# A change to a kernel

A Trainium2 kernel in raw Bass. Each change is traced through the code before it is run; then its result is given, and at the end why.

## The inputs

From the reference program:

~~~python
kernel_name = 'mk_flamingo_gated_d1_seqx_r4_ca9f71'
~~~

The reference program's inputs, by name, type and shape:

~~~text
x: float32 [4, 512, 256]
ctx_512: float32 [4, 1601, 128]
g_xattn: float32 [1]
g_ffn: float32 [1]
L0_xattn_Wk: float32 [256, 256]
L0_xattn_bk: float32 [256]
L0_xattn_Wq: float32 [256, 256]
L0_xattn_bq: float32 [256]
L0_xattn_Wv: float32 [256, 256]
L0_xattn_bv: float32 [256]
L0_xattn_Wck: float32 [128, 256]
L0_xattn_bck: float32 [256]
L0_xattn_Wcq: float32 [256, 256]
L0_xattn_bcq: float32 [256]
L0_xattn_Wcv: float32 [128, 256]
L0_xattn_bcv: float32 [256]
L0_xattn_Wp: float32 [256, 256]
L0_xattn_bp: float32 [256]
L0_ffn_sg: float32 [704, 256]
L0_ffn_su: float32 [704, 256]
L0_ffn_sd: float32 [256, 704]
L0_ffn_rg: float32 [7, 704, 256]
L0_ffn_ru: float32 [7, 704, 256]
L0_ffn_rd: float32 [7, 256, 704]
L0_ffn_wr: float32 [7, 256]
L0_ffn_rb: float32 [7]
~~~

## The kernel

This version passes the check below. Parts that the changes do not touch are left out, as marked.

~~~python
from contextlib import ExitStack
import numpy as np
import concourse.bass as bass
from concourse import mybir
F32 = mybir.dt.float32
BF16 = mybir.dt.bfloat16
U32 = mybir.dt.uint32
ACT = mybir.ActivationFunctionType
ALU = mybir.AluOpType
AX_X = mybir.AxisListType.X
P = 128
B, T, C = 4, 512, 256
TC, CC = 1601, 128
H, D = 16, 16
NB = 4
NS = NB + 2
NU = B * H
TT = T // P
NT = B * TT
# ... lines 20 to 22 left out
NE, I = 7, 704
# ... lines 24 to 26 left out
CUTS = [(c * CH + i, min(P, CH - i)) for c in range(2) for i in range(0, CH, P)]
IT = len(CUTS)
# ... lines 29 to 32 left out
NTOK = B * T
# ... lines 34 to 42 left out
MROWS = 2
# ... lines 44 to 47 left out
MAX_PIECES = [("cross", qt, j) for qt in range(TT) for j in range(NCH)] + [("tail",), ("pair",), ("self", 2), ("self", 3)]
NMAX = len(MAX_PIECES)
X, Y = True, False
GROUPS = [[(X, 0, 0), (X, 1, 512)], [(X, 2, 0), (Y, 0, 512)], [(X, 3, 0), (X, 4, 512)], [(X, 5, 0), (Y, 1, 512)],
          [(X, 6, 0), (X, 7, 512)], [(X, 8, 0), (Y, 2, 512), (Y, 3, 768)], [(X, 9, 0), (X, 10, 512)],
          [(X, 11, 0), (X, 12, 512)]]
BUFFER = [0, 1, 2, 3, 4, 5, 2, 3]
BUF_AT = [0, 1024, 2048, 3072, 4096, 5120]
# ... lines 56 to 62 left out
REST_CUTS = [(0, 172), (172, 342), (342, T)]
MASKED = [(0, 1), (1, 3), (2, 5), (3, 5)]
WHERE = {(c, kt): BUF_AT[BUFFER[g]] + c0 for g, grp in enumerate(GROUPS) for c, kt, c0 in grp}
NR = 4
# ... lines 67 to 73 stand in the diff
def schedule():
# ... lines 75 to 102 stand in the diff
        step(u, u % NR, u > 0, True, True)
    with eng.Fori(0, TURNS) as i:
        for h in range(GH):
            step(i * GH + (BEGUN + h), (BEGUN + h) % NR, True, True, True, i, h)
    for u in range(GH * TURNS + BEGUN, NU):
        step(u, u % NR, True, u + 1 < NU, u + 2 < NU)
# ... lines 109 to 114 left out
def program(nc, a):
    ctx = ExitStack()
    with ctx:
        def sb(name, shape, dt=F32):
            return ctx.enter_context(nc.sbuf_tensor(name, shape, dt))
        def sem(name):
            return ctx.enter_context(nc.semaphore(name))
        q_parts = nc.dram_tensor("q_parts", (NU, D, 3, 2 * T), BF16, kind="Internal").ap()
        k_parts = nc.dram_tensor("k_parts", (NU, D, 3, T + TC), BF16, kind="Internal").ap()
        o_parts = nc.dram_tensor("o_parts", (NU, P, T), F32, kind="Internal").ap()
        recip_rows = nc.dram_tensor("recip_rows", (NGRP, 2, GH, T), F32, kind="Internal").ap()
        xn_rows = nc.dram_tensor("xn_rows", (NTOK, C), F32, kind="Internal").ap()
        ps = ctx.enter_context(nc.psum_tensor("ps", [P, 7, 512], F32))
        ps7 = ctx.enter_context(nc.psum_tensor("ps7", [P, 512], F32))
        x = sb("x", [P, NT, C])
        xnT = sb("xnT", [P, B, 2, T])
        yT = xnT[:, :, :, :].rearrange("p b k t -> p (b k) t")
        shared = sb("shared", [P, NT * C])
        xn = shared[:, :].rearrange("p (t c) -> p t c", t=NT)
# ... lines 134 to 145 left out
        identb = sb("identb", [P, P], BF16)
# ... lines 147 to 153 left out
        wp = sb("wp", [P, 2, C])
        bqk = sb("bqk", [P, 4, 2])
        bv = sb("bv", [P, 3, C])
        gates = sb("gates", [P, 2])
        tg = sb("tg", [P, 2])
        wr = sb("wr", [P, 2, NE])
        rb = sb("rb", [P, E8])
        desc = sb("desc", [P, E8])
        st = sb("st", [P, NT, 6])
        mv = sb("mv", [P, NT, 2])
        sd = sb("sd", [P, NT])
        rs = sb("rs", [P, NT])
        work = sb("work", [P, 3 * 1024])
# ... lines 167 to 169 left out
        kst = [region("kst")[:, r * KSIZE:(r + 1) * KSIZE] for r in range(NR - 1)]
        qst = [region("qst")[:, r * QSIZE:(r + 1) * QSIZE] for r in range(NR - 1)]
        kst.append(shared[:, 0:KSIZE])
        qst.append(shared[:, KSIZE:KSIZE + QSIZE])
        kst = [k.bitcast(BF16) for k in kst]
        qst = [q.bitcast(BF16).rearrange("p (i t) -> p i t", i=2) for q in qst]
        vst = region("vst").rearrange("p (r t w) -> p r t w", r=VR, t=VT)
# ... lines 177 to 183 stand in the diff
        den = work[:, 0:4 * DW].rearrange("p (q t) -> p q t", q=4)
        recip = work[:, 4 * DW:6 * DW].rearrange("p (s t) -> p s t", s=2)
        cross_recip, self_recip, self_num = [work[:, i * T:(i + 1) * T] for i in (3, 4, 5)]
        cross_num = [shared[:, 6 * T:7 * T], shared[:, 7 * T:8 * T]]
        wr_cols = sb("wr_cols", [P, 2, VW])
        router = sb("router", [P, 4 * NT * E8])
# ... lines 190 to 193 left out
        m1 = sb("m1", [P, NT])
        m2 = sb("m2", [P, NT])
        km = sb("km", [P, NT])
        e2 = sb("e2", [P, NT])
        rd = sb("rd", [P, NT])
        weight = sb("weight", [P, TOP, NT])
        tile_expert = sb("tile_expert", [P, NSLOT], U32)
        slot_table = sb("slot_table", [P, NSLOT, 2], U32)
# ... lines 202 to 215 left out
        before, ones, slot_of, bounds, below, tile_no, tile_begin, token_no, spare_row = [
            rconst[:, c0:c1] for c0, c1 in ROUTE_AT]
# ... lines 218 to 235 left out
        table = rt(NSLOT)
        empty = rt(NSLOT)
        result_at = rt(NSLOT)
        back = rt(NSLOT)
# ... lines 240 to 248 stand in the diff
        gate_s = work[:, 4 * P:4 * P + I].rearrange("p (c i) -> p c i", c=2)
# ... lines 250 to 259 stand in the diff
        scr = [S[f"scr{i}"] for i in range(NS)]
        stack = [S[f"stack{i}"] for i in range(NR)]
        sequence = [S["x_first"], S["seq1"], S["seq2"], S["seq3"]]
        gathered = [S["gathered0"], S["gathered1"]]
# ... lines 264 to 269 stand in the diff
        first_loads = [
            (wck, a["Wck"]), (wcv, a["Wcv"]), (ctxT[:, 0:first_cols], a["ctxT"][:, 0:first_cols]), (bqk[:, :, :], a["bqk"]),
        ]
        early_loads = [
# ... lines 274 to 288 left out
        for b in range(1, B):
            later_loads.append((*sequences(b, b + 1), sequence[b]))
            for c0, c1 in ((b * TC, b * TC + TC // 2), (b * TC + TC // 2, (b + 1) * TC)):
                later_loads.append((ctxT[:, c0:c1], a["ctxT"][:, c0:c1], sequence[b]))
# ... lines 293 to 354 left out
        def _(sp):
# ... lines 356 to 379 left out
            for n, p in enumerate(pieces):
                if p[0] != "split":
                    continue
                _, b, t, hf, c0, c1 = p
                s = split_of[n]
                i = s - (FIRST + NB)
                if i == 0:
                    for k in range(NS):
                        sp.wait_ge(scr[k], 16 * uses(k, FIRST))
                    sp.wait_ge(S["pool_chain"], 3 * NR)
# ... lines 390 to 392 left out
                sp.wait_ge(S["split_done"], s + 1)
                sp.dma_start(scratch(b, t, hf, c0, c1), cut_slot(s)[:, :, 0:c1 - c0]).then_inc(scr[s % NS], 16)
# ... lines 395 to 400 left out
            sp.wait_ge(S["pool_chain"], 3 * NR + 1)
# ... lines 402 to 404 left out
            def sums_store(v):
                sp.wait_ge(S["o_evac"], v + 1)
                sp.dma_start(o_parts[bass.ds(v, 1)].rearrange("a p t -> (a p) t"), osb).then_inc(S["o_written"], 16)
            def den_load(j, h0=0, h1=GH):
                sp.wait_ge(S["parts_free"], j + 1)
                sp.wait_ge(S["o_written"], j * (16 * GH) + 16 * h1)
                heads = o_parts[bass.ds(j * GH + h0, h1 - h0)]
                for q in range(4):
                    src = heads[:, VW * q + D:VW * q + D + 1, :].rearrange("u a (d t) -> (u a) d t", t=DW)
                    sp.dma_start(den[h0 * D:h1 * D, q, :], src).then_inc(S["den_in"], 16)
            def num_load(j, q, h0=0, h1=GH):
                dst = [yT[:, bass.ds(j, 1), :].rearrange("p a t -> p (a t)"), *cross_num, self_num][q]
                sp.dma_start(dst[h0 * D:h1 * D, :], o_parts[bass.ds(j * GH + h0, h1 - h0)][:, VW * q:VW * q + D, :]
                             ).then_inc(S["num_in"], 16)
            def recip_store(j):
                sp.wait_ge(S["recip_done"], j + 1)
                for s in range(2):
                    sp.dma_start(recip_rows[bass.ds(j, 1), s, :, :].rearrange("a u (d t) -> (a u) d t", t=DW), recip[:, s, :]
                                 ).then_inc(S["recip_out"], 16)
            def recip_load(j):
                sp.wait_ge(S["recip_out"], j * 32 + 32)
                for s, dst in enumerate((cross_recip, self_recip)):
                    src = recip_rows[bass.ds(j, 1), s, :, :].rearrange("a u t -> (a u) t").unsqueeze(1)
                    sp.dma_start(dst, src.to_broadcast([GH, D, T])).then_inc(S["recip_in"], 16)
            def head(u, j=None, h=None, loads=True):
                sp.wait_ge(S["qk_done"], u * NG + NG)
# ... lines 431 to 445 left out
            for u in range(BEGUN):
                head(u)
            with sp.Fori(0, TURNS - 1) as i:
                for h in range(GH):
                    head(i * GH + (BEGUN + h), i, h)
            for h in range(GH):
                u = (TURNS - 1) * GH + BEGUN + h
                head(u, TURNS - 1, h, u + NR < NU)
                if u == NU - NR:
                    sp.dma_start(weights[:, SHARED, :], a["experts"][SHARED]).then_inc(S["shared_load"], 16)
            den_load(NGRP - 1, 0, GH - 2)
            for q in range(4):
                num_load(NGRP - 1, q, 0, GH - 2)
            sums_store(NU - 2)
            den_load(NGRP - 1, GH - 2, GH - 1)
            for q in range(4):
                num_load(NGRP - 1, q, GH - 2, GH - 1)
            sp.wait_ge(S["o_evac"], NU)
            for q, dst in enumerate([yT[:, NGRP - 1, :], *cross_num, self_num]):
                sp.dma_start(dst[P - D:P, :], osb[VW * q:VW * q + D, :]).then_inc(S["num_in"], 16)
            recip_store(NGRP - 1)
# ... lines 467 to 474 stand in the diff
            sp.dma_start(a["out"][NTOK:NTOK + P], xn[:, NT - 1, :]).then_inc(S["rows_out"], 16)
            for e in range(NE - 1):
                sp.dma_start(weights[:, e, :], a["experts"][e]).then_inc(S["routed_load"], 16)
            sp.wait_ge(S["routed"], 1)
            sp.dma_start(weights[:, NE - 1, :], a["experts"][NE - 1]).then_inc(S["routed_load"], 16)
            for b in range(B):
# ... lines 481 to 486 left out
        def _(pe):
            def layer_turn(bank, b, k):
                for t in range(TT):
                    mm = pe.transpose(bank[:, t * P:(t + 1) * P], xn[:, b * TT + t, k * P:(k + 1) * P], ident[:, :])
                return mm
            def max_product(v, r, c, out):
# ... lines 493 to 500 left out
                elif kind == "tail":
# ... lines 502 to 504 left out
                elif kind == "pair":
                    pe.matmul(out[:, 0:2 * P], identb[:, :], maskq[:, :], start=True, stop=False)
                    pe.matmul(out[:, 0:P], qs[:, 0:P], ks[0:KROWS, 0:P], start=False, stop=True)
                    pe.matmul(out[:, 2 * P:4 * P], qs[:, P:2 * P], ks[0:KROWS, 0:2 * P], start=True, stop=False)
                    mm = pe.matmul(out[:, 3 * P:4 * P], identb[:, :], maskq[:, 0:P], start=False, stop=True)
                else:
# ... lines 511 to 513 left out
                    mm = pe.matmul(out[:, n - P:n], identb[:, :], maskq[:, 0:P], start=False, stop=True)
                return mm
            def bank_free(u, *item):
                at = ENTRIES.index(item)
                at -= RING if ENTRIES[at - RING][0] != "spare" else 2 * RING
                before = ENTRIES[at]
                step = u if at >= 0 else u - 1
                if before[0] == "max":
# ... lines 522 to 536 stand in the diff
                bk = ps[:, n % 7, :]
                if n >= 7:
                    pe.wait_ge(S["prep_freed"], n - 6)
                b = p[1]
# ... lines 541 to 547 stand in the diff
                    _, v, c = p
                    if v == 0 and c == 0:
                        pe.wait_ge(S["pool_chain"], 3 * NR)
                        pe.wait_ge(S["setup_done"], 1)
# ... lines 552 to 554 left out
                elif p[0] == "turn":
                    if p[2] == 0:
                        pe.wait_ge(S["loaded"], LOADED)
                        pe.wait_ge(S["ln_done"], TT * (b + 1))
                    mm = layer_turn(bk, b, p[2])
                elif p[0] == "split":
                    _, _, t, hf, c0, c1 = p
# ... lines 562 to 566 left out
                    else:
                        mm = pe.matmul(bk[:, 0:c1 - c0], wck[:, hf * P:(hf + 1) * P],
                                       ctxT[:, b * TC + c0:b * TC + c1], start=True, stop=True)
                else:
                    t = p[2]
                    if t < TT:
                        for k in range(2):
                            mm = pe.matmul(bk[:, 0:C], xnT[:, b, k, t * P:(t + 1) * P], wv[:, k, :],
                                           start=(k == 0), stop=(k == 1))
                    else:
                        k0 = (t - TT) * P
# ... lines 578 to 581 left out
            def score(u, r, g, i):
                cross, kt, c0 = GROUPS[g][i]
# ... lines 584 to 592 left out
                if i == len(GROUPS[g]) - 1:
                    mm.then_inc(S["qk_done"], 1)
            def values(u, r, phase):
                pe.wait_ge(S["exp_done"], u * NG + EXPS_BY[phase])
                pe.wait_ge(S["masked"], u * TT + MASKS_BY[phase])
                for n, (cross, kt) in enumerate(PHASES[phase]):
# ... lines 599 to 601 left out
                    for b0, b1, q in [(*c, q) for q, c in enumerate(REST_CUTS)] if rest else [(first, T, kt % 3 if cross else 3)]:
                        c0 = WHERE[cross, kt] + b0 - first
                        mm = pe.matmul(ps[32 * q:32 * q + VW, 6, b0:b1], vst[0:kn, r % VR, TT + kt if cross else kt, :],
                                       pr[0:kn, c0:c0 + b1 - b0], start=(phase == 0),
                                       stop=(phase == NPH - 1), skip_group_check=True)
                mm.then_inc(S["pv_done"], 1)
            def step(u, r, prev, nxt, nxt2, group=None, h=None):
                for item in PE_ORDER:
                    if item[0] == "score":
                        g = item[1]
                        if item[2] == 0:
                            if g == 0:
                                pe.wait_ge(S["rows_ready"], u * 16 + 16)
                            if prev or g >= 2:
                                pe.wait_ge(S["exp_done"], u * NG + (g - 1))
                        score(u, r, g, item[2])
                    elif item[0] == "values" and item[1] == NPH - 1:
                        if prev:
                            values(u - 1, (r - 1) % NR, NPH - 1)
# ... lines 621 to 632 stand in the diff
                            max_piece(u, r, c)
                        elif c >= BACK and nxt2:
                            if c == BACK:
                                r2 = (r + 2) % NR
                                pe.wait_ge(stack[r2], (u + 2 - r2) * (96 // NR) + 96)
                            max_piece(u, r, c)
                if isinstance(u, int) and u == 1:
                    pe.wait_ge(S["pool_chain"], 3 * NR + 3)
            pe.wait_ge(S["prep_freed"], len(pieces))
            run_steps(pe, step)
            values(NU - 1, (NU - 1) % NR, NPH - 1)
            def logits():
                pe.wait_ge(S["wr_ready"], 1)
                pe.wait_ge(S["xn_freed"], 2 * B)
                for k in range(2):
                    for b in range(B):
                        mm = pe.matmul(ps7[VW * b:VW * (b + 1), :], wr_cols[:, k, :], xnT[:, b, k, :],
                                       start=(k == 0), stop=(k == 1), skip_group_check=True)
                mm.then_inc(S["logits_mm"], 1)
            def turn_logits():
                pe.wait_ge(S["logits_out"], 1)
                for t in range(TT):
                    mm = pe.transpose(ps7[:, t * P:(t + 1) * P], logit_rows[:, t * P:(t + 1) * P], ident[:, :])
                mm.then_inc(S["logits_turned"], 1)
            pe.wait_ge(S["late"], LATE)
            pe.wait_ge(S["max_red"], NU * NMAX - MAXED)
            pe.wait_ge(S["rows_evac"], NU)
            def project(b):
                pe.wait_ge(S["y_done"], 2 * b + 2)
                for t in range(b * TT, (b + 1) * TT):
                    bk = ps[:, 4 + t % 3, 0:C]
                    if t == 2:
                        pe.wait_ge(S["o_evac"], NU)
# ... lines 666 to 670 left out
            def turn_xn(b):
                pe.wait_ge(S["ln_done"], NT + TT * (b + 1))
                if b > 0:
                    pe.wait_ge(S["x2_ready"], NT)
                for k in range(2):
                    if XN_BANK.index(XN_BANK[2 * b + k]) < 2 * b + k:
                        pe.wait_ge(S["xn_freed"], 1 + XN_BANK.index(XN_BANK[2 * b + k]))
                    layer_turn(ps[:, XN_BANK[2 * b + k], :], b, k).then_inc(S["xn_turned"], 1)
            def shared_up(tb, it0=0, it1=IT):
                for it in range(it0, it1):
                    k0 = tb * IT + it
                    if k0 >= 2:
                        pe.wait_ge(S["h_done"], k0 - 1)
# ... lines 684 to 690 left out
            def shared_down(tb, t0=0, t1=TT):
                if tb and t0 == 0:
                    pe.wait_ge(S["acc_done"], tb)
                pe.wait_ge(S["h_done"], (tb + 1) * IT)
# ... lines 695 to 699 left out
                if t1 == TT:
                    mm.then_inc(S["down_mm"], 1)
            def count_tokens():
                pe.wait_ge(S["took_ready"], 1)
# ... lines 704 to 706 left out
                mm.then_inc(S["counts_mm"], 1)
            def fill_table(c):
                for n in range(4 * c, 4 * c + 4):
                    pe.wait_ge(S["lane_ready"], n + 1)
# ... lines 711 to 713 left out
                    mm.then_inc(S["table_mm"], 1)
# ... lines 715 to 719 left out
            def up(i, b, e, c):
# ... lines 721 to 805 left out
        def _(act):
# ... lines 807 to 809 left out
            def first_part(n):
                _, b, t, hf, c0, c1 = pieces[n]
# ... lines 812 to 817 left out
            def second_part(n):
                _, b, t, hf, c0, c1 = pieces[n]
# ... lines 820 to 823 left out
            def rows(v, r, out):
                act.wait_ge(S["rows_tr"], v + 1)
                if not (isinstance(v, int) and v == 0):
                    act.wait_ge(S["rows_ready"], v * 16)
                act.activation(rowst[:, :], out[0:MROWS * 2 * TT, 0:P], ACT.Copy).then_inc(S["rows_evac"], 1)
                act.wait_ge(S["rows_evac"], v + 1)
                act.dma_start(qst[r][KROWS:KROWS + MROWS, :, :].rearrange("p i t -> p (i t)"), rowst[:, :]
                              ).then_inc(S["rows_ready"], 16)
# ... lines 832 to 846 left out
            def sums_out(u):
                act.wait_ge(S["pv_done"], u * NPH)
                if not (isinstance(u, int) and u == 1):
                    act.wait_ge(S["o_written"], u * 16 - 16)
                act.activation(osb[:, :], ps[:, 6, :], ACT.Copy).then_inc(S["o_evac"], 1)
            def step(u, r, prev, nxt, nxt2, group=None, h=None):
                for g in range(NG):
                    act.wait_ge(S["qk_done"], u * NG + (g + 1))
                    if g == 2 and prev:
                        act.wait_ge(S["pv_done"], u * NPH)
                    if g == 6:
                        act.wait_ge(S["pv_done"], u * NPH + 2)
                    n = sum(width(c, kt) for c, kt, _ in GROUPS[g])
                    c0 = BUF_AT[BUFFER[g]]
                    act.activation(pr[:, c0:c0 + n],
                                   ps[:, 2 * (g % 2):2 * (g % 2) + 2, :].rearrange("p b n -> p (b n)")[:, 0:n],
                                   ACT.Exp, scale=SCALE).then_inc(S["exp_done"], 1)
                    if g == 1 and prev:
                        if isinstance(u, int) and u == 1:
# ... lines 866 to 873 stand in the diff
            sums_out(NU)
            act.wait_ge(S["o_evac"], NU)
            for q in range(4):
                src = osb[VW * q + D:VW * q + D + 1, :].rearrange("a (d t) -> a d t", t=DW)
                act.dma_start(den[P - D:P, q, :], src).then_inc(S["den_in"], 16)
            def xn_out(b):
                for n in (2 * b, 2 * b + 1):
                    act.wait_ge(S["xn_turned"], n + 1)
                    act.activation(xnT[:, b, n % 2, :], ps[:, XN_BANK[n], :], ACT.Copy).then_inc(S["xn_freed"], 1)
# ... lines 883 to 897 stand in the diff
            deviations(3 + B, 2, 3)
            shared_silu(0, 1, 2)
            deviations(4 + B, 3, 4)
            shared_silu(0, 2, IT)
# ... lines 902 to 905 left out
            act.activation(logit_rows, ps7[:, :], ACT.Copy).then_inc(S["logits_out"], 1)
            shared_silu(1, 1, IT)
            act.wait_ge(S["gap_ready"], 1)
            act.activation(e2[:, :], e2[:, :], ACT.Exp).then_inc(S["exp2_done"], 1)
            act.wait_ge(S["counts_mm"], 1)
            act.activation(running[:, 0, LEAD:, :].rearrange("p t e -> p (t e)"), ps[:, 6, NT * E8:2 * NT * E8], ACT.Copy
                           ).then_inc(S["counts_out"], 1)
            shared_silu(2)
            shared_silu(3)
            act.wait_ge(S["table_mm"], 8)
            act.activation(table, ps7[:, 0:NSLOT], ACT.Copy)
            act.activation(slot_weight[:, :], ps7[:, NSLOT:2 * NSLOT], ACT.Copy).then_inc(S["table_out"], 1)
            def turn(i):
                for c in range(2):
                    act.wait_ge(S["up2_mm"], i * 2 + (c + 1))
                    act.activation(gate_s[:, c, :], ps[:, 2 * c, 0:CH], ACT.Silu).then_inc(S["silu2_done"], 1)
                for c in range(2):
                    act.wait_ge(S["h_turned"], i * 2 + (c + 1))
                    bank = ps[:, 6, :] if c == 0 else ps7
                    m = CUTS[2][1]
                    act.activation(hidT[:, 3 * c:3 * c + 2, :].rearrange("p i t -> p (i t)"), bank[:, 0:2 * P], ACT.Copy)
                    act.activation(hidT[0:m, 3 * c + 2, :], bank[0:m, 2 * P:3 * P], ACT.Copy).then_inc(S["hT_ready"], 1)
            turn(0)
            with act.Fori(1, NSLOT) as i:
# ... lines 930 to 935 stand in the diff
            pool.wait_ge(S["pool_chain"], 2)
            pool.memset(vst[:, :, :, D:D + 1], 1.0).then_inc(S["pool_chain"], 1)
            pool.wait_ge(S["pool_chain"], 3)
            def fill_rows(r, n):
                pool.memset(kst[r][0:KROWS, T + TC:T + CPAD], 0.0).then_inc(S["pool_chain"], 1)
                pool.wait_ge(S["pool_chain"], n + 1)
                pool.memset(kst[r][KROWS:KROWS + MROWS, 0:T + TC], 1.0).then_inc(S["pool_chain"], 1)
                pool.wait_ge(S["pool_chain"], n + 2)
                pool.memset(kst[r][KROWS:KROWS + MROWS, T + TC:T + CPAD], 0.0).then_inc(S["pool_chain"], 1)
                pool.wait_ge(S["pool_chain"], n + 3)
            for r in range(NR - 1):
                fill_rows(r, 3 + 3 * r)
            for n, p in enumerate(pieces):
                if p[0] != "split":
                    continue
                _, b, t, hf, c0, c1 = p
                s = split_of[n]
                w = c1 - c0
                if s:
                    pool.wait_ge(S["split_done"], s)
                pool.wait_ge(S["mid_done"], s + 1)
                pool.tensor_tensor(cut_slot(s)[:, place_of(t)[2], 0:w], res_slot(s)[:, 0:w],
                                   cut_slot(s)[:, place_of(t)[1], 0:w], ALU.subtract).then_inc(S["split_done"], 1)
                if n in BIAS_AT:
                    tile = BIAS_AT.index(n)
                    pool.wait_ge(S["bias_gated"], 1)
                    pool.wait_ge(S["ln_done"], (tile // TT + 1) * TT)
                    pool.wait_ge(S["split_done"], s + 1)
                    pool.tensor_tensor(x[:, tile, :], x[:, tile, :], bv[:, 2, :], ALU.add).then_inc(S["x_biased"], 1)
                    pool.wait_ge(S["x_biased"], tile + 1)
            def value_copy(v, r):
                src = v_all[:, bass.ds(v, 1), :, :]
                pool.tensor_copy(vst[:, r % VR:r % VR + 1, :, 0:D], src).then_inc(S["v_ready"], 1)
            def den_sums(j):
                pool.wait_ge(S["den_in"], j * 64 + (192 if isinstance(j, int) else 64))
# ... lines 971 to 975 left out
            def num_sums(j):
                y = group_out(j)
                pool.wait_ge(S["num_in"], j * 64 + (192 if isinstance(j, int) else 64))
# ... lines 979 to 984 left out
            def outputs(j):
# ... lines 986 to 988 left out
                pool.tensor_tensor(y, y, cross_recip, ALU.mult).then_inc(S["y_cross"], 1)
                pool.tensor_tensor(self_num, self_num, self_recip, ALU.mult).then_inc(S["y_self"], 1)
                pool.wait_ge(S["y_cross"], j + 1)
                pool.wait_ge(S["y_self"], j + 1)
                pool.nop(nofuse=True)
                pool.tensor_tensor(y, y, self_num, ALU.add).then_inc(S["y_done"], 1)
                pool.wait_ge(S["y_done"], j + 1)
                pool.nop(nofuse=True).then_inc(S["parts_free"], 1)
            def mask(u, n0, n1):
                for n in range(n0, n1):
                    kt, g = MASKED[n]
                    exps = pr[:, WHERE[Y, kt]:WHERE[Y, kt] + P]
                    pool.wait_ge(S["exp_done"], u * NG + (g + 1))
# ... lines 1002 to 1005 left out
            def step(u, r, prev, nxt, nxt2, group=None, h=None):
                mask(u, 0, 1)
                if nxt:
                    if prev:
                        pool.wait_ge(S["pv_done"], u * NPH)
                    value_copy(u + 1, (r + 1) % NR)
                    pool.wait_ge(S["v_ready"], u + 2)
                mask(u, 1, 2)
                mask(u, 2, TT)
                if h == DENS_IN:
                    den_sums(group)
                if h == SUMS_IN:
                    num_sums(group)
                if h == OUT_IN:
                    outputs(group)
            pool.wait_ge(S["prep_freed"], len(pieces))
            value_copy(0, 0)
            pool.wait_ge(S["v_ready"], 1)
            fill_rows(NR - 1, 3 * NR)
            pool.nop(nofuse=True).then_inc(S["parts_free"], 1)
            run_steps(pool, step)
            den_sums(NGRP - 1)
            num_sums(NGRP - 1)
            outputs(NGRP - 1)
            def gather(i):
                if i >= 2:
                    pool.wait_ge(S["turned"], i - 1)
                pool.indirect_dma_start(out=xg[:, i % 2, :], out_offset=None, in_=xn_rows,
                                        in_offset=bass.IndirectOffsetOnAxis(slot_table[:, i, 0:1], 0)
                                        ).then_inc(gathered[i % 2], 16)
            def scatter(i):
                if i:
                    pool.wait_ge(S["scattered"], i * 16)
                else:
                    pool.wait_ge(S["based"], 16 * B)
# ... lines 1041 to 1048 stand in the diff
            gather(2)
            for i in range(NSLOT):
                if i + 3 < NSLOT:
                    gather(i + 3)
                scatter(i)
        @block.vector
        def _(dve):
# ... lines 1056 to 1060 left out
            def row_sums(t0, t1):
                for t in range(t0, t1 - 1):
                    dve.bn_stats(st[:, t, :], x[:, t, :])
                link(dve.bn_stats(st[:, t1 - 1, :], x[:, t1 - 1, :]))
            def variances(t0, t1):
                for t in range(t0, t1 - 1):
                    dve.bn_aggr(mv[:, t, :], st[:, t, :])
                link(dve.bn_aggr(mv[:, t1 - 1, :], st[:, t1 - 1, :]))
                dve.tensor_scalar(sd[:, t0:t1], mv[:, t0:t1, 1], EPS, None, ALU.add).then_inc(S["std_ready"], 1)
            def scale_rows(t):
                dve.tensor_scalar(xn[:, t, :], x[:, t, :], mv[:, t, 0:1], rs[:, t:t + 1],
                                  ALU.subtract, ALU.mult).then_inc(S["ln_done"], 1)
            def reduce_bank(v, c, out):
# ... lines 1074 to 1080 left out
                elif piece[0] == "tail":
                    m, out = mx[:, :, NCH], out[:, 0:TT * TAIL].rearrange("p (q k) -> p q k", q=TT)
                elif piece[0] == "pair":
# ... lines 1084 to 1087 left out
            def reduce_piece(u, c):
                dve.wait_ge(S["max_mm"], u * NMAX + (c + 1))
                v, piece = (u + 1, c + DONE) if c < BACK else (u + 2, c - BACK)
                reduce_bank(v, piece, bank_of("max", c)).then_inc(S["max_red"], 1)
            def max_parts(v, i):
                if i == 0:
                    if not (isinstance(v, int) and v == 0):
                        dve.wait_ge(S["max_red"], v * NMAX + (NMAX - MAXED))
                    dve.tensor_reduce(mneg[:, 1, :], mx[:, :, :], AX_X, ALU.max).then_inc(S["m_all"], 1)
                if i == 1:
                    dve.wait_ge(S["m_all"], v + 1)
                    dve.tensor_scalar(mparts[:, 0, :, :], mneg[:, :, :], -1.0, None, ALU.mult).then_inc(S["m_hi"], 1)
                if i == 2:
                    dve.wait_ge(S["m_hi"], v + 1)
                    dve.scalar_tensor_tensor(out=mparts[:, 1, :, :], in0=mneg[:, :, :], scalar=-1.0,
                                             in1=mparts[:, 0, :, :], op0=ALU.mult, op1=ALU.subtract
# ... lines 1104 to 1109 stand in the diff
                for later in range(B):
                    ahead, t0 = turn_at[later] - n, later * TT
                    if ahead == LN_SUMS_AT[later]:
                        dve.wait_ge(sequence[later], 48 if later else 16)
                    if 0 <= LN_SUMS_AT[later] - ahead < TT:
                        row_sums(t0 + LN_SUMS_AT[later] - ahead, t0 + LN_SUMS_AT[later] - ahead + 1)
                    if ahead == LN_STD_AT[later]:
                        variances(t0, t0 + TT)
                    if ahead == LN_ROWS_AT[later]:
                        dve.wait_ge(S["sqrt_done"], 1 + later)
                        link(dve.reciprocal(rs[:, t0:t0 + TT], sd[:, t0:t0 + TT]))
                    if 0 <= LN_ROWS_AT[later] - ahead < TT:
                        scale_rows(t0 + LN_ROWS_AT[later] - ahead)
                if n == SETUP:
# ... lines 1124 to 1126 left out
                    dve.tensor_copy(identb[:, :], ident[:, :]).then_inc(S["setup_done"], 1)
                if n == SETUP + 12:
                    dve.wait_ge(S["tanh_done"], 1)
                    dve.tensor_scalar(bv[:, 2, :], bv[:, 2, :], tg[:, 0:1], None, ALU.mult).then_inc(S["bias_gated"], 1)
                dve.wait_ge(S["prep_mm"], n + 1)
                if p[0] == "max":
                    _, v, c = p
                    reduce_bank(v, c, bk).then_inc(S["prep_freed"], 1)
                    if (v, c) == (0, NMAX - 1):
# ... lines 1136 to 1138 left out
                elif p[0] == "turn":
                    if b == B - 1:
                        dve.wait_ge(S["split_done"], SWITCH)
                    dve.tensor_copy(xnT[:, b, p[2], :], bk).then_inc(S["prep_freed"], 1)
                elif p[0] == "split":
                    _, _, t, hf, c0, c1 = p
                    s = split_of[n]
                    dve.wait_ge(S["hi_done"], s + 1)
                    if s >= NS:
                        dve.wait_ge(S["split_done"], s - NS + 1)
                    dve.scalar_tensor_tensor(out=res_slot(s)[:, 0:c1 - c0], in0=bk[:, 0:c1 - c0],
                                             scalar=bqk[:, t, hf:hf + 1], in1=cut_slot(s)[:, place_of(t)[0], 0:c1 - c0],
                                             op0=ALU.add, op1=ALU.subtract).then_inc(S["prep_freed"], 1)
                else:
                    t = p[2]
                    kn = CTAIL if t == VT - 1 else P
                    dve.tensor_tensor(v_all[0:kn, b * H:(b + 1) * H, t, :],
                                      bk[0:kn, 0:C].rearrange("p (h d) -> p h d", h=H),
                                      bv[0:kn, 0 if t < TT else 1, :].rearrange("p (h d) -> p h d", h=H),
                                      ALU.add).then_inc(S["prep_freed"], 1)
# ... lines 1159 to 1192 stand in the diff
            dve.wait_ge(S["x_biased"], NT)
            def tail_stats(t):
                dve.wait_ge(S["x2_ready"], t + 1)
                if t % TT < TT - 1:
# ... lines 1197 to 1200 left out
            def tail_scale(t):
                if t % TT == 0:
                    dve.wait_ge(S["sqrt_done"], 1 + B + t // TT)
                    link(dve.reciprocal(rs[:, t:t + TT], sd[:, t:t + TT]))
                scale_rows(t)
            def residual(t):
                dve.wait_ge(S["proj_mm"], t + 1)
                dve.scalar_tensor_tensor(out=x[:, t, :], in0=ps[:, 4 + t % 3, 0:C], scalar=tg[:, 0:1], in1=x[:, t, :],
                                         op0=ALU.mult, op1=ALU.add).then_inc(S["x2_ready"], 1)
            def second_norm(t0, t1):
                for t in range(t0, t1):
# ... lines 1212 to 1223 stand in the diff
            second_norm(2 * TT, 3 * TT)
            shared_hidden(0, 1, 2)
            second_norm(3 * TT, NT)
            shared_hidden(0, 2, IT)
# ... lines 1228 to 1231 left out
            for b in range(B):
                ins = dve.tensor_tensor(lg[:, b * TT:(b + 1) * TT, 0:NE],
                                        ps7.rearrange("p (t b w) -> p t b w", t=TT, b=B)[:, :, b, 0:NE],
                                        rb[:, 0:NE].unsqueeze(1).to_broadcast([P, TT, NE]), ALU.add)
            link(ins)
            def first_largest(src, m, s):
# ... lines 1238 to 1240 left out
                link(dve.tensor_tensor(key[:, :, :], s[:, :, :], desc[:, :].unsqueeze(1).to_broadcast(full), ALU.mult))
# ... lines 1242 to 1245 left out
            link(dve.scalar_tensor_tensor(out=lg[:, :, :], in0=s1[:, :, :], scalar=-3e38, in1=lg[:, :, :],
                                          op0=ALU.mult, op1=ALU.add))
            first_largest(lg, m2, s2)
            dve.tensor_tensor(took, s1, s2, ALU.add).then_inc(S["took_ready"], 1)
# ... lines 1250 to 1256 left out
            def shared_out(tb):
                dve.wait_ge(S["down_mm"], tb + 1)
# ... lines 1259 to 1263 left out
            def first_slots():
                link(dve.memset(running[:, :, 0:LEAD, :], 0.0))
                dve.wait_ge(S["counts_out"], 1)
# ... lines 1267 to 1291 left out
            def table_parts(k):
# ... lines 1293 to 1298 left out
                if k:
                    dve.wait_ge(S["table_mm"], 4)
# ... lines 1301 to 1307 left out
            def table_lanes(k, n0, n1):
                full = [P, 4, P]
                for n in range(n0, n1):
                    g = 4 * k + n
                    if g >= 2:
                        dve.wait_ge(S["table_mm"], g - 1)
                    dve.tensor_tensor(in_lane[:, g % 2], slot_of.unsqueeze(1).to_broadcast(full),
                                      lane[:, k, 4 * n:4 * n + 4].unsqueeze(2).to_broadcast(full), ALU.is_equal
                                      ).then_inc(S["lane_ready"], 1)
            def finish_table():
                dve.wait_ge(S["table_out"], 1)
# ... lines 1319 to 1324 left out
            def rows_turned(i, b, bank=5):
                dve.wait_ge(S["turned"], i + 1)
                dve.tensor_copy(xgT[:, b, :, :].rearrange("p k t -> p (k t)"), ps[:, bank, 0:2 * P]).then_inc(S["xT_ready"], 1)
            def hidden(i):
                for c in range(2):
                    dve.wait_ge(S["silu2_done"], i * 2 + (c + 1))
                    dve.tensor_tensor(hid[:, c, :], gate_s[:, c, :], ps[:, 2 * c + 1, 0:CH], ALU.mult).then_inc(S["h2_done"], 1)
# ... lines 1332 to 1368 left out
def kernel(**inputs):
# ... lines 1370 to 1383 left out
    def expert_weights(g, u, d, cuts):
        dn = np.zeros((P, IT, C), np.float32)
        for it, (i0, m) in enumerate(cuts):
            dn[:m, it] = d.T[i0:i0 + m]
        gate, up = [w.T.reshape(2, P, I).transpose(1, 0, 2) for w in (g, u)]
# ... lines 1389 to 1415 left out
~~~

## The check

Each version is built for the chip and then run in the instruction-level simulator with its race detector on. The run must end, and the outputs must be finite and agree with the reference within bounds. A version can fail by a data race, a semaphore race, a deadlock, NaN or inf, wrong values, a read of memory that it has not written, or a refusal by the build. The simulator fills memory that was never written with NaN and refuses most reads of bytes that still belong to an earlier tile. The race detector takes semaphore waits and drains, with what follows from them, as order. Queue order serves between TensorE's matmuls and transposes, except in the row-tile case below; on another engine it does not order a compute instruction's write after an earlier compute instruction's read, whatever the distance. It also counts as data races, when nothing orders them, two engines on one PSUM bank and 32-partition quadrant, reads included; two matmuls from different row tiles of one tiling mode into one bank and quadrant; and two Pool instructions in which different Q7 cores both read or both write the same 16 partitions, the cores being counted from each operand's start partition. A wait on an engine's compute instruction covers its earlier compute instructions. Most reads of SBUF or PSUM bytes last written under another tensor's name are refused, padding included.

## Change 1, to the kernel above

~~~diff
--- before.py
+++ after.py
@@ -67,7 +67,7 @@
 VR = 2
 CPAD = CT * P
 KSIZE, QSIZE = (T + CPAD) // 2, T
-BACK = 5
+BACK = 4
 DONE = NMAX - BACK
 MAXED = NMAX + DONE
 LN_SUMS_AT, LN_STD_AT, LN_ROWS_AT = [15, 20, 20, 20], [10, 15, 15, 15], [8, 11, 11, 11]
@@ -75,28 +75,29 @@
     out = []
     for g in range(NG):
         out.append(("max", 2 * g))
+        if g == 3:
+            out.append(("rows",))
         out += [("score", g, i) for i in range(len(GROUPS[g]))]
         out.append(("max", 2 * g + 1))
         if g == 1:
             out.append(("values", 3))
         if g == 3:
-            out += [("rows",), ("values", 0)]
+            out += [("spare", 0), ("values", 0)]
         if g == 5:
-            out += [("spare",), ("values", 1)]
+            out += [("spare", 1), ("values", 1)]
         if g == 7:
             out.append(("values", 2))
     return out
 PE_ORDER = schedule()
-ENTRIES = [item for item in PE_ORDER if item[0] in ("max", "spare", "rows")]
+ENTRIES = [item for item in PE_ORDER if item[0] in ("max", "spare")]
 RING = 3
 assert len(ENTRIES) % RING == 0
 XN_BANK = [0, 1, 4, 5, 6, 4, 5, 6]
-SCALE_LAG = 5
 GH = P // D
 NGRP = NU // GH
 BEGUN = GH - 2
 TURNS = NGRP - 1
-DENS_IN, RECIP_IN, SUMS_IN, OUT_IN, RECIP_AT = 3, 4, 6, 7, 3
+DENS_IN, RECIP_IN, SUMS_IN, OUT_IN, RECIP_AT = 3, 4, 6, 7, 6
 assert GH % NR == 0 and BEGUN >= 2
 def run_steps(eng, step):
     for u in range(BEGUN):
@@ -177,7 +178,8 @@
         pr = big[:, 0:BUF_END]
         mx = sb("mx", [P, TT, NCH + 1])
         mneg = sb("mneg", [P, 2, TT])
-        mparts = sb("mparts", [P, MROWS, 2, TT], BF16)
+        mcols = sb("mcols", [P, P], BF16)
+        mparts = mcols[:, 0:MROWS * 2 * TT].rearrange("p (m i t) -> p m i t", m=MROWS, i=2)
         rowst = sb("rowst", [MROWS * 2 * TT, P], BF16)
         osb = work[:, 2 * T:3 * T]
         DW = T // D
@@ -240,9 +242,9 @@
         weights = arena[:, 0:(NE + 1) * WE].rearrange("p (e w) -> p e w", e=NE + 1)
         wgus = weights[:, SHARED, 0:4 * I].rearrange("p (k i) -> p k i", k=2)
         wds = weights[:, SHARED, 4 * I:WE].rearrange("p (i c) -> p i c", i=IT)
-        sg = shared[:, 0:2 * T].rearrange("p (b t) -> p b t", b=2)
         hT = [work[:, :].rearrange("p (i t) -> p i t", i=IT),
-              shared[:, 2 * T:2 * T + IT * T].rearrange("p (i t) -> p i t", i=IT)]
+              shared[:, 0:IT * T].rearrange("p (i t) -> p i t", i=IT)]
+        HT_TILES = IT * T // C
         xg = wp
         yt = bv
         xgT = work[:, 0:4 * P].rearrange("p (b k t) -> p b k t", b=2, k=2)
@@ -250,10 +252,10 @@
         hid = work[:, 4 * P + I:4 * P + 2 * I].rearrange("p (c i) -> p c i", c=2)
         hidT = work[:, 4 * P + 2 * I:4 * P + 2 * I + IT * P].rearrange("p (i t) -> p i t", i=IT)
         names = ("loaded first_load early late masks_load x_first seq1 seq2 seq3 setup_done ln_done std_ready sqrt_done prep_mm prep_freed hi_done mid_done "
-                 "split_done scr0 scr1 scr2 scr3 scr4 scr5 stack0 stack1 stack2 stack3 v_ready qk_done exp_done pv_done max_mm max_red "
+                 "split_done scr0 scr1 scr2 scr3 scr4 scr5 stack0 stack1 stack2 stack3 v_ready qk_done exp_done pv_done max_mm max_red mcols_clear "
                  "m_all m_hi m_split rows_tr rows_evac rows_ready masked o_evac o_written parts_free den_in num_in den_half den_sum num_half num_sum recip_done recip_out recip_in y_cross y_self y_done dve_chain "
                  "pool_chain proj_mm xn_turned xn_freed x2_ready tanh_done bias_gated x_biased wr_ready logits_mm logits_out logits_turned gap_ready exp2_done "
-                 "first_rows rows_out took_ready counts_mm counts_out lane_ready table_mm table_out "
+                 "rows_out took_ready counts_mm counts_out lane_ready table_mm table_out "
                  "shared_load routed_load route_load up_mm silu_done h_done down_mm acc_done gathered0 gathered1 turned xT_ready "
                  "up2_mm silu2_done h2_done h_turned hT_ready down2_mm y_ready scattered based routed").split()
         S = {n: sem(n) for n in names}
@@ -264,6 +266,7 @@
         block = ctx.enter_context(nc.Block())
         def bank_of(*item):
             return (ps[:, 4, :], ps[:, 5, :], ps7[:, :])[ENTRIES.index(item) % RING]
+        rows_bank = ps[:, 6, 0:P]
         def sequences(b0, b1):
             return (x[:, b0 * TT:b1 * TT, :], a["x"][b0 * T:b1 * T].rearrange("(t p) c -> p t c", p=P))
         first_cols = PREP_CHUNKS[0][1]
@@ -467,8 +470,7 @@
             recip_load(NGRP - 1)
             sp.wait_ge(S["pv_done"], NU * NPH)
             sp.dma_start(rconst, a["route"]).then_inc(S["route_load"], 16)
-            sp.wait_ge(S["first_rows"], 16)
-            for b in range(1, B):
+            for b in range(B):
                 sp.wait_ge(S["ln_done"], NT + TT * (b + 1))
                 sp.dma_start(xn_rows[b * T:(b + 1) * T].rearrange("(t p) c -> p t c", p=P),
                              xn[:, b * TT:(b + 1) * TT, :]).then_inc(S["rows_out"], 16)
@@ -522,15 +524,13 @@
                     n = step * NMAX + (before[1] + 1)
                     if not (isinstance(n, int) and n <= 0):
                         pe.wait_ge(S["max_red"], min(n, NU * NMAX - MAXED) if isinstance(n, int) else n)
-                elif before[0] == "rows":
-                    pe.wait_ge(S["rows_evac"], step + 2)
             def max_piece(u, r, c):
                 bank_free(u, "max", c)
                 v, piece, slot = (u + 1, c + DONE, r + 1) if c < BACK else (u + 2, c - BACK, r + 2)
                 max_product(v, slot % NR, piece, bank_of("max", c)).then_inc(S["max_mm"], 1)
             def max_rows(v, out):
                 pe.wait_ge(S["m_split"], v + 1)
-                pe.matmul(out[0:MROWS * 2 * TT, 0:P], mparts[:, :, :, :].rearrange("q m i t -> q (m i t)"), identb[:, :],
+                pe.matmul(out, mcols[:, :], identb[:, :],
                           start=True, stop=True).then_inc(S["rows_tr"], 1)
             pe.wait_ge(S["first_load"], FIRST_LOADS)
             for n, p in enumerate(pieces):
@@ -541,7 +541,7 @@
                 if n == REST_OF_FIRST:
                     pe.wait_ge(S["early"], EARLY)
                 if n == ROWS_AT:
-                    max_rows(0, ps7)
+                    max_rows(0, ps7[:, 0:P])
                 if b > 0 and n == begin[b]:
                     pe.wait_ge(sequence[b], 48)
                 if p[0] == "max":
@@ -621,12 +621,15 @@
                     elif item[0] == "values":
                         if item[1] == 0:
                             pe.wait_ge(S["v_ready"], u + 1)
-                            if prev:
+                            if nxt:
+                                pe.wait_ge(S["rows_evac"], u + 2)
+                            elif prev:
                                 pe.wait_ge(S["o_evac"], u)
                         values(u, r, item[1])
                     elif item[0] == "rows" and nxt:
-                        bank_free(u, "rows")
-                        max_rows(u + 1, bank_of("rows"))
+                        if prev:
+                            pe.wait_ge(S["o_evac"], u)
+                        max_rows(u + 1, rows_bank)
                     elif item[0] == "max":
                         c = item[1]
                         if c < BACK and nxt:
@@ -866,8 +869,8 @@
                             for k in range(NB):
                                 act.wait_ge(scr[k], 16 * uses(k, NSPLIT))
                         sums_out(u)
-                    if g == 3 and nxt:
-                        rows(u + 1, (r + 1) % NR, bank_of("rows"))
+                    if g == 2 and nxt:
+                        rows(u + 1, (r + 1) % NR, rows_bank)
             for k in range(NB, NS):
                 act.wait_ge(scr[k], 16 * uses(k, NSPLIT))
             run_steps(act, step)
@@ -883,15 +886,20 @@
             def shared_silu(tb, it0=0, it1=IT):
                 for it, (i0, m) in [*enumerate(SHARED_CUTS)][it0:it1]:
                     k0 = tb * IT + it
+                    if it == 0 and tb >= 2:
+                        act.wait_ge(S["down_mm"], tb - 1)
+                    if it == 0 and tb == 1:
+                        act.wait_ge(S["rows_out"], 16 * (HT_TILES // TT))
+                    if k0 == 0:
+                        act.wait_ge(S["recip_out"], 32 * NGRP)
+                    if k0 == 2:
+                        act.wait_ge(S["den_in"], 64 * (NGRP + 2))
+                        act.wait_ge(S["num_in"], 64 * (NGRP + 2))
+                    if k0 == 3:
+                        act.wait_ge(S["y_done"], NGRP)
                     act.wait_ge(S["up_mm"], k0 + 1)
-                    if k0 >= 2:
-                        act.wait_ge(S["h_done"], k0 - 1)
-                    else:
-                        act.wait_ge(S["first_rows"], 16)
-                    act.activation(sg[0:m, k0 % 2, :], ps[0:m, 2 * (k0 % 2), :], ACT.Silu).then_inc(S["silu_done"], 1)
+                    act.activation(hT[tb % 2][0:m, it, :], ps[0:m, 2 * (k0 % 2), :], ACT.Silu).then_inc(S["silu_done"], 1)
             deviations(1 + B, 0, 1)
-            act.wait_ge(S["ln_done"], NT + TT)
-            act.dma_start(xn_rows[0:T].rearrange("(t p) c -> p t c", p=P), xn[:, 0:TT, :]).then_inc(S["first_rows"], 16)
             deviations(2 + B, 1, 2)
             xn_out(0)
             shared_silu(0, 0, 1)
@@ -930,6 +938,7 @@
                 turn(i)
         @block.gpsimd
         def _(pool):
+            pool.memset(mcols[:, :], 0.0).then_inc(S["mcols_clear"], 1)
             pool.memset(v_all[:, :, VT - 1, :], 0.0).then_inc(S["pool_chain"], 1)
             pool.wait_ge(S["pool_chain"], 1)
             pool.memset(vst[:, :, :, D + 1:VW], 0.0).then_inc(S["pool_chain"], 1)
@@ -1041,8 +1050,7 @@
                 pool.wait_ge(S["y_ready"], i + 1)
                 pool.indirect_dma_start(out=a["out"], out_offset=bass.IndirectOffsetOnAxis(slot_table[:, i, 1:2], 0),
                                         in_=yt[:, i % 2, :], in_offset=None, compute_op=ALU.add).then_inc(S["scattered"], 16)
-            pool.wait_ge(S["first_rows"], 16)
-            pool.wait_ge(S["rows_out"], 16 * B)
+            pool.wait_ge(S["rows_out"], 16 * B + 16)
             pool.wait_ge(S["routed"], 1)
             gather(0)
             gather(1)
@@ -1104,6 +1112,7 @@
                                              ).then_inc(S["m_split"], 1)
             dve.wait_ge(S["early"], EARLY)
             dve.wait_ge(S["pool_chain"], 1)
+            dve.wait_ge(S["mcols_clear"], 1)
             for n, p in enumerate(pieces):
                 bk = ps[:, n % 7, :]
                 b = p[1]
@@ -1159,34 +1168,31 @@
             def reciprocals(j):
                 dve.wait_ge(S["den_sum"], j + 1)
                 dve.reciprocal(recip[:, :, :], den[:, 2:4, :]).then_inc(S["recip_done"], 1)
-            def step(u, r, prev, nxt, nxt2, group=None, h=None):
-                for c in range(NMAX):
-                    if (c < BACK and nxt) or (c >= BACK and nxt2):
+            def reduce_pieces(u, c0, c1, nxt2=True, group=None):
+                for c in range(c0, c1):
+                    if c < BACK or nxt2:
                         reduce_piece(u, c)
-                    if nxt and c == BACK - 1:
+                    if c == BACK - 1:
                         for i in range(3):
                             max_parts(u + 1, i)
-                    if h == RECIP_IN and c == RECIP_AT:
+                    if group is not None and c == RECIP_AT:
                         reciprocals(group)
-            run_steps(dve, step)
+            for u in range(BEGUN):
+                reduce_pieces(u, 0, NMAX)
+            reduce_pieces(BEGUN, 0, BACK)
+            with dve.Fori(0, TURNS) as i:
+                for h in range(GH):
+                    u = i * GH + (BEGUN + h)
+                    reduce_pieces(u, BACK, NMAX, group=i if h == RECIP_IN else None)
+                    reduce_pieces(u + 1, 0, BACK)
+            reduce_pieces(NU - 2, BACK, NMAX, nxt2=False)
             def shared_hidden(tb, it0=0, it1=IT):
-                if tb == 1 and it0 == 0:
-                    dve.wait_ge(S["rows_out"], 16 * B)
-                if tb >= 2:
-                    dve.wait_ge(S["down_mm"], tb - 1)
                 for it, (i0, m) in [*enumerate(SHARED_CUTS)][it0:it1]:
                     k0 = tb * IT + it
-                    if k0 == 0:
-                        dve.wait_ge(S["recip_out"], 32 * NGRP)
-                    if k0 == 2:
-                        dve.wait_ge(S["den_in"], 64 * (NGRP + 2))
-                        dve.wait_ge(S["num_in"], 64 * (NGRP + 2))
-                    if k0 == 3:
-                        dve.wait_ge(S["y_cross"], NGRP)
                     dve.wait_ge(S["silu_done"], k0 + 1)
                     up = ps[0:m, 2 * (k0 % 2) + 1, :] if it < WHOLE else ps[m:2 * m, 2 * (k0 % 2), :]
-                    dve.tensor_tensor(hT[tb % 2][0:m, it, :], sg[0:m, k0 % 2, :], up,
-                                      ALU.mult).then_inc(S["h_done"], 1)
+                    h = hT[tb % 2][0:m, it, :]
+                    dve.tensor_tensor(h, h, up, ALU.mult).then_inc(S["h_done"], 1)
             dve.wait_ge(S["late"], LATE)
             link(dve.memset(wr_cols[:, :, :], 0.0))
             dve.tensor_copy(wr_cols[:, :, 0:NE], wr[:, :, :]).then_inc(S["wr_ready"], 1)
@@ -1212,12 +1218,13 @@
                     residual(t)
                     if t > t0:
                         tail_stats(t - 1)
-                    if t >= t0 + SCALE_LAG:
-                        tail_scale(t - SCALE_LAG)
+                    if t == t0 + TT:
+                        for s in range(t0, t):
+                            tail_scale(s)
                     if t == TT + 1:
                         reciprocals(NGRP - 1)
                 tail_stats(t1 - 1)
-                for t in range(max(t0, t1 - SCALE_LAG), t1):
+                for t in range(t1 - TT, t1):
                     tail_scale(t)
             second_norm(0, 2 * TT)
             shared_hidden(0, 0, 1)
~~~

### Trace

1. Hunks in order.
- `BACK` 5→4, so `DONE` = NMAX−4. `MAX_PIECES` has TT·NCH + 4 entries; a max index runs to 2·7+1 = 15, so NMAX = 16 if NCH = 3. Then `DONE` = 12, `MAXED` = 28.
- `schedule`: "rows" moves to before score group 3; "spare" 0 and 1; `ENTRIES` drops rows. `RECIP_AT` 3→6, `SCALE_LAG` removed.
- `mcols` [P,128] BF16 replaces `mparts`, which becomes a view; new semaphore `mcols_clear`.
- `sg` removed; `hT[1]` moves to `shared[:, 0:IT*T]`; `HT_TILES` = IT·T/C.
- `first_rows` removed; SP stores all b; Pool waits `rows_out` 16·B+16.
- `rows_bank` = ps bank 6, columns 0:128; PE and ACT use it.
- `shared_silu` writes hT directly and takes over the waits; `shared_hidden` multiplies in place.
- DVE steps are unrolled by `reduce_pieces`; `second_norm` scales in whole groups.

2. Ring. Entries: 16 max + 2 spare = 18, divisible by 3. Order: m0..m6 at 0–6; g=3 gives m6, m7, then spare 0 at index 8; m8..m11 at 9–12; spare 1 at 13; m12..m15 at 14–17. `bank_free` takes at−3, or at−6 when that is spare. For m10 (index 11) at−3 = 8 is spare, so index 5 = m5. For m13 (index 15) at−3 = 12 is m11. For m14 (16) at−3 = 13, spare, so index 10 = m9. For m0 at −3: index 15 = m13 of u−1. These hold. Is `ENTRIES.index(item)` unique? ("spare",0) and ("spare",1) are distinct and never looked up. In step order, does spare reach a branch? "spare" matches neither score, values, rows nor max, so it is skipped.

3. Piece order. c<4 covers u+1 pieces 12..15; c≥4 covers u+2 pieces 0..11. The last four are tail, pair, self 2, self 3. The prologue products come from `pieces`, whose building is left out; it presumably uses `MAXED`: v=0 gets 16, v=1 gets `DONE` = 12. 28 matches. Total pieces in steps: NU·16−28. For u = NU−2, c<4 only, count (NU−2)·16+4 = NU·16−28. Match.

4. DVE loop. Prior `run_steps`: u in 0..BEGUN−1, Fori TURNS·GH, the rest to NU−1. GH = 8, NU = 64, BEGUN = 6, NGRP = 8, TURNS = 7. 7·8+6 = 62, so u = 62 and 63 remain. New: u 0..5 all; u=6 c 0..3; loop i=0..6, h=0..7: u = 6..61 back half and u+1 = 7..62 front; then `reduce_pieces(62, 4, 16, nxt2=False)`, where every c≥4 and no `nxt2` does nothing, and `c == BACK - 1` is not met. Counts agree. For c≥4 at u=61, u+2 = 63 is in range.

5. `max_parts(u+1)` follows c=3. It waits `max_red` ≥ v·16+(16−28) = (u+1)·16−12 = u·16+4: exactly reduced pieces through c=3 of u. In the back half, piece 0 for v=u+2 writes `mx` after the m_all reduction of v=u+1; the wait `m_all` ≥ v+1 in i=1 drains that read. `mneg` rewrites: m_all reduce of v+1 writes `mneg` after the reads of v by tensor_scalar and scalar_tensor_tensor; `m_hi` is waited; the scalar_tensor_tensor of v signals `m_split`. Next write of `mneg[:,0]` or of `mneg[:,1]`: intervening reduce_piece waits `max_mm`, PE-side; is PE ordered after `m_split`? `max_rows(v)` waits `m_split` ≥ v+1 in PE order, before later max products of that step (c≥6 follows "rows" at g=3, after m6). Thus a DVE wait for max_mm of c=7 covers it. Does c=4, 5 or 6 write `mneg[:,0]`? A reduction writing `mneg` is in left-out lines (pair, self probably, pieces 13–15, c=1..3). cross/tail write `mx`. So the next `mneg` writes come at c=1..3 of u+1, covered.

6. `mcols` write hazard: `mparts` of v+1 overwritten after PE's `max_rows(v)` read. DVE writes `mparts` for v+1 after max_red of step u+1; max_mm of those lies after "rows" of step u in PE order. A wait on a later matmul covers earlier ones. First: Is `max_rows(0)` before DVE's write for v=1? v=1 parts come in step u=0 c=3, far after. Good.

7. `mcols` memset: Pool first instruction, DVE waits `mcols_clear` before the pieces loop. PE waits `m_split`, which is after on DVE. The semaphore is in the new names. [128,128] BF16 transposed by identity: matmul(out [128,128], lhsT=mcols, rhs=identb): out[m,n] = mcols[n,m]. Rows 0:16 are wanted (2·2·4 = 16). Operands legal, all written. Region beyond 16 columns is zero.

8. Why M=128 matters: bank 6 carries the pv accumulators with 32q:32q+VW rows, `start=(phase==0)`. The padded product writes all four quadrants × columns 0:128 with first_mm, clearing bits over the full bank. Then `values` phase 0 uses start=True on every piece, for four quadrants. Do phase 0's own start=True matmuls break accumulation? Unchanged by the diff.

9. Bank 6 timing. In step u: "values",3 of u−1 after g=1; then ACT `sums_out(u)` at g==1 with prev, waits pv_done u·NPH, evacuates; then PE "rows" before score 3 waits `o_evac` ≥ u, writes bank 6; ACT `rows` at g==2 waits `rows_tr` ≥ v+1, evacuates; PE values 0 waits `rows_evac` ≥ u+2. ACT's sums_out at `u` increments o_evac: at u=1 first, count 1; so step u has o_evac u. Matches. For u=0 not prev: bank 6 was last used by prep with n%7=6; `prep_freed` ≥ len(pieces) waited. Good. For nxt false (u=63): falls to `elif prev` o_evac 63. Good.

10. Deadlock check. ACT at g==2: exp of group 2 issued first, then `rows(u+1)` waits `rows_tr` ≥ u+2, and `rows_ready` ≥ (u+1)·16. PE's "rows" comes after m6, before score(3). PE before it needs exp_done u·NG+(g−1): for g=2 score, exp 1, given. m6 needs bank_free: index 6 → 3 = m3: max_red u·16+4, DVE. `max_rows(u+1)` waits `m_split` ≥ u+2: DVE after c=3. c=3 was issued at g=1. m_split thus needs nothing later. c=4 at PE waits `stack[r2]` for (u+2): loads by SP head, left out; they depend on qk_done of earlier units. ACT at g=2 with prev waits pv_done u·NPH, issued after g=1. At u=0: `rows_ready` ≥16 from rows(0). Good. Does m4's stack wait moved earlier by BACK matter? c=4 is at g=2, before c=5 at g=2's end; slot r+2 of u+2 is freed by u−2's end. SP `head(u)` loads u+NR after qk_done of u; u+2's load issues after qk_done of u−2. No cycle.

11. Scores read qst rows of u+1: `rows_ready` wait (u)·16+16 at g=0. In `rows`, rowst rewriting waits `rows_ready` v·16. The qst[r] row write for u+1 in slot (u+1)%4: earlier readers, u−3. Fine. `max_product` reads only `qs` rows presumably [0:KROWS].

12. RECIP_AT 3→6 with RECIP_IN = 4 at u's back half. Its wait den_sum ≥ j+1 comes from Pool `den_sums` at h=3. Formerly c=3 of the same h=4. DVE at c=6 of h=4, Pool at end of step h=3. Pool step h=3 needs exps of step u(h=3), done before. OK. With `h == RECIP_IN` u = i·8+6+4, same mapping. `group is not None` with a Fori index: fine. SP's recip_store position: left out, in head at some h; the same unit step remains.

13. Tail. `hT[1]` = shared[0:4... ]: IT = 6 from CUTS with CH=352: 128,128,96 twice = 6; IT·T = 3072 columns. `shared` is NT·C = 4096 columns, 16 tiles. HT_TILES = 12 tiles; wait at tb=1: rows_out ≥ 16·(12//4) = 48. `rows_out` is incremented by b=0,1,2,3 and the extra row store `xn[:, NT-1]`. Can 48 be met by other increments? DMAs on the SP queue can finish out of order: four or five stores are in flight on one semaphore. The SP waits `ln_done` ≥ NT+TT(b+1) before each, but not completion of the previous one. So rows_out ≥ 48 could be reached by stores 0, 1 and 3, or by partial counts, while store 2 is unfinished. The skill's DMA page says completion is not FIFO per issuing engine, and two DMAs in flight sharing a semaphore let a wait pass early. The earlier code waited 16·B = 64, while a further rows_out increment (the `NTOK` store) existed; that count was over b=1..3 (48) plus that store (16) = all of them. The new one waits for a strict subset.

14. Does something order stores 3 and 4 after ACT's wait? Store 3 is issued once `ln_done` ≥ NT+16 = 32, DVE's last tail scales in `second_norm(3*TT, NT)`. ACT's wait at tb=1 comes after `shared_silu(0,2,IT)`, which follows `deviations(4+B,3,4)`, and DVE runs `shared_hidden(0,2,IT)` after the last second_norm. ACT's k0=4 wait on up_mm needs h_done from DVE (PE waits `h_done` k0−1 = 3), which follows the last scales. So store 3 is already issued, possibly in flight, when ACT waits for 48; the fifth store follows it at once. Nothing makes those increments come after the wait.

15. Are the lines between SP's stores relevant? The printed loop shows only the `ln_done` wait and `dma_start`; there is no `wait_ge(rows_out)` between. So the value 48 can be met by different increments: the definition of a semaphore race. It is also a data race in effect, since store 2 may still read `shared` tiles 8–11 while silu writes columns 0..3071; the detector names the semaphore first if it judges a wait by what can meet it.

16. Other tail waits: `shared_silu` at k0=0 writes hT[0] in `work`: columns 0:512 (den, recip) need recip_out 32·8. k0=2 writes 1024:1536 (osb): den_in and num_in 64·10. Columns 512:1024 at k0=1: DW = 32, so den and recip end at 192; free. k0=3: y_done = NGRP, since cross_recip, self_recip, self_num lie at 3T..6T. Good. At tb≥2, down_mm tb−1 covers PE reads of hT[tb%2]. Dropping `h_done` in silu: PE's up_mm k0 waits h_done k0−1, covering bank reuse. In-place multiply legal: one PSUM input.

17. second_norm: t0=0,t1=8: at t=t0+TT=4 scales 0..3, end 4..7; for t1−t0=4 only the end. `x2` stats precede through `sqrt_done` waits: ACT deviations(1+B,0,1) needs tail_stats(3), done at t=4. Good. `cross_num` at shared 3072:4096 = tiles 12–15, written later than y_done; qst/kst overlays finished.

18. Forecast. Prep, ring, bank 6 and loop counts close. The `rows_out` wait at 48 while up to five unordered stores share the semaphore remains open, on printed lines, and it is expected to be reported as a semaphore race at ACT's tb=1 wait. A detector that judges only memory order would call it a data race on `shared`; that reading ranks second, a pass third.

Verdict before the run: it fails with a semaphore race (chance of passing: 17 in 100).

### Result

The version failed with a semaphore race.

~~~text
SemaphoreRace: Activation (I-5194) waits for semaphore $172 rows_out >= 48, which can be met by SP (I-768) (incremented it to 16), SP (I-770) (incremented it to 32), SP (I-772) (incremented it to 48) and also by SP (I-772) (incremented it to 48), SP (I-774) (incremented it to 64), SP (I-775) (incremented it to 80): on hardware the wait may pass after either.
~~~

## Trying a fix

Steps 13 to 15 found it: Activation (I-5194) waits `rows_out` >= 48 for stores I-768, I-770 and I-772, but I-774 and I-775 are unordered against it. SP must hold both until 48 has arrived; one wait before the fourth store does so, and Pool's total of 80 stays.

~~~diff
--- before.py
+++ after.py
@@ -473,4 +473,6 @@
             for b in range(B):
                 sp.wait_ge(S["ln_done"], NT + TT * (b + 1))
+                if b == HT_TILES // TT:
+                    sp.wait_ge(S["rows_out"], 16 * b)
                 sp.dma_start(xn_rows[b * T:(b + 1) * T].rearrange("(t p) c -> p t c", p=P),
                              xn[:, b * TT:(b + 1) * TT, :]).then_inc(S["rows_out"], 16)
~~~

With the SP wait, only the three stores of tiles 0 to 11 can bring `rows_out` to 48, and I-774 and I-775 come after those increments. The stores need nothing that SP issues later, so no cycle arises. Pool still counts all five. What remains is a fault hidden behind the first, most likely in the overlay of `hT[1]` on `xn` or in an early wait of `shared_silu` whose matmul order is left out; it weighs little. Chance of passing: 82 in 100.

The patched version passed the check.

The run confirms that holding the fourth and fifth stores until 48 has arrived removes the reported race; no second fault showed, and the patched version was not run on a chip. It cures the fault: the fourth and fifth increments are now ordered after the three that ACT's wait counts, and Pool's total of 80 still covers five stores. It gives up the overlap of the last two stores, and of SP's expert loads behind them, with the first three. The forecast's remark on the matmul order in `shared_silu` guesses at left-out lines.

## Why change 1 failed

The rule that decides the case: a count may not be met by an increment that is ordered neither after the wait nor after the increments it was meant to count. The Trainium skill's DMA page supports it: completion is not FIFO per issuing engine.

Before the change both waits took a full total, 64 on `rows_out` and 16 on `first_rows`, so no spare increment existed.

A chip could be harmed: Silu could overwrite tiles that a store is still reading, so that `xn_rows` takes wrong rows (not run).

The trace in hindsight. The forecast was right, by the right cause; steps 13 and 15 decided it.

Step 5 errs in "c≥6 follows "rows" at g=3": m6 is issued before rows, so the first later product is c = 7, which the step then uses. Step 14 overstates "store 3 is already issued": `ln_done` 32 only permits SP to issue it; nothing in the code shows it issued when ACT waits. Step 11 errs in "Scores read qst rows of u+1": the wait for `u * 16 + 16` that it quotes covers the rows of units up to u, `rows(0)` giving the first 16. None of these changes the finding.

The failing run settles the semaphore race. Step 18's second reading, a data race on `shared`, has the same root, and the patched version passed without either. Steps 3, 5, 10 and 12 lean on left-out lines (the prep pieces, the `mneg` writers, `head`); the pass shows no fault there, but no run tested those hunks alone.

To carry over. When a wait for all DMAs on a semaphore is narrowed to the first few, check that every later DMA on the same semaphore is ordered after the wait or after the increments that it counts; if one is ordered after neither, the partial count does not say which ones landed.
